# A change to a kernel

A Trainium2 kernel in Tile for eight cores. Each change is traced through the code before it is run; then its result is given, and at the end why.

## The inputs

From the reference program:

~~~python
kernel_name = 'mk_sandwich_d1_jaxref_r8_c51f67'
~~~

The reference program's inputs, by name, type and shape, before any split over the cores:

~~~text
L0_attn_hidden_states: bfloat16 [1, 1024, 256]
L0_attn_q_a_w: bfloat16 [192, 256]
L0_attn_q_a_ln_w: bfloat16 [192]
L0_attn_q_b_w: bfloat16 [3072, 192]
L0_attn_kv_a_w: bfloat16 [1088, 256]
L0_attn_kv_a_ln_w: bfloat16 [64]
L0_attn_kv_b_w: bfloat16 [4096, 64]
L0_attn_o_w: bfloat16 [256, 2048]
L0_attn_sp_q_w: bfloat16 [256, 256]
L0_attn_sp_k_w: bfloat16 [256, 256]
L0_attn_sp_v_w: bfloat16 [256, 256]
L0_attn_sp_o_w: bfloat16 [256, 256]
L0_attn_gate_w: bfloat16 [2, 256]
L0_attn_gate_b: bfloat16 [2]
L0_ffn_up_kernel: bfloat16 [256, 1024]
L0_ffn_up_bias: bfloat16 [1024]
L0_ffn_down_kernel: bfloat16 [1024, 256]
L0_ffn_down_bias: bfloat16 [256]
~~~

## The kernel

This version passes the check below.

~~~python
import numpy as np
import ml_dtypes
from concourse import bass, mybir
BF = mybir.dt.bfloat16
F32 = mybir.dt.float32
I32 = mybir.dt.int32
ACT = mybir.ActivationFunctionType
OP = mybir.AluOpType
AX = mybir.AxisListType
ROWS = ("core_a", "core_b", "hbm")
GROUPS = [list(range(8))]
SC_MAIN = 192.0 ** -0.5
SC_PAT = 0.25
def input_shard_spec():
    return {
        "L0_attn_hidden_states": (None, ROWS, None),
        "L0_attn_q_b_w": (ROWS, None),
        "L0_attn_kv_b_w": (ROWS, None),
        "L0_attn_o_w": (None, ROWS),
        "L0_attn_sp_q_w": (ROWS, None),
        "L0_attn_sp_k_w": (ROWS, None),
        "L0_attn_sp_v_w": (ROWS, None),
        "L0_ffn_up_kernel": (None, ROWS),
        "L0_ffn_down_kernel": (ROWS, None),
    }
def _rope_tables():
    inv = 1.0 / 10000.0 ** (np.arange(0, 64, 2, dtype=np.float32) / 64)
    ang = np.outer(inv, np.arange(1024, dtype=np.float32)).astype(np.float32)
    ang = np.tile(ang, (4, 1)).reshape(128, 2, 512)
    return np.stack([np.cos(ang), np.sin(ang)], 2).astype(ml_dtypes.bfloat16)
def kernel(tc, ins, outs):
    nc = tc.nc
    rope_d = nc.inline_tensor(_rope_tables(), name="rope_tab")
    pid = nc.sync.partition_id()
    with (
        tc.sbuf_pool(name="sb", bufs=1) as sb,
        tc.sbuf_pool(name="pp", bufs=4) as pp,
        tc.psum_pool(name="ps", bufs=3) as ps,
        tc.psum_pool(name="pa", bufs=2) as pa,
        tc.manual_schedule(),
    ):
        _body(tc, nc, ins, outs[0], rope_d, pid, sb, pp, ps, pa)
def _body(tc, nc, ins, out_d, rope_d, pid, sb, pp, ps, pa):
    def s_tile(shape=(128, 2, 512), dt=F32):
        return ps.tile(list(shape), dt, name="s", tag="s")
    def a_tile(shape, dt):
        return pa.tile(shape, dt, name="a", tag="a")
    def T(shape, dt, name):
        return sb.tile(shape, dt, name=name)
    qa = ins["L0_attn_q_a_w"]
    kva = ins["L0_attn_kv_a_w"]
    qb = ins["L0_attn_q_b_w"]
    x = T([128, 256], BF, "x")
    w1 = T([128, 256], BF, "w1")
    w2 = T([128, 256], BF, "w2")
    w3 = T([128, 256], BF, "w3")
    w4 = T([128, 256], BF, "w4")
    qbn = T([128, 2, 192], BF, "qbn")
    qbp = T([128, 192], BF, "qbp")
    kvb = T([128, 4, 64], BF, "kvb")
    lnq = T([128, 2], BF, "lnq")
    lnk = T([128, 1], BF, "lnk")
    gb = T([128, 2], BF, "gb")
    rope = T([128, 2, 2, 512], BF, "rope")
    wq = T([128, 512], BF, "wq")
    ow = T([128, 2, 256], BF, "ow")
    spo = T([128, 2, 256], BF, "spo")
    ubias = T([1, 1024], BF, "ubias")
    dbias = T([1, 256], BF, "dbias")
    nc.scalar.preload_act_table_set("natural_log_exp_and_others")
    nc.sync.dma_start(out=x[:], in_=ins["L0_attn_hidden_states"][0, :, :])
    nc.scalar.dma_start(out=w3[34:66, :], in_=ins["L0_attn_sp_q_w"][:, :])
    nc.scalar.dma_start(out=w3[66:98, :], in_=ins["L0_attn_sp_k_w"][:, :])
    nc.sync.dma_start(out=w1[:], in_=qa[0:128, :])
    nc.scalar.dma_start(out=w2[0:64, :], in_=qa[128:192, :])
    nc.scalar.dma_start(out=w2[64:128, :], in_=kva[0:64, :])
    nc.sync.dma_start(out=w4[:], in_=kva[bass.ds(pid * 128 + 64, 128), :])
    nc.sync.dma_start(out=kvb[:], in_=ins["L0_attn_kv_b_w"][:, :].rearrange("(g d) c -> d g c", g=4))
    qln = ins["L0_attn_q_a_ln_w"]
    kln = ins["L0_attn_kv_a_ln_w"]
    nc.sync.dma_start(out=lnq[:, 0:1], in_=qln[0:128].unsqueeze(1))
    nc.sync.dma_start(out=lnq[0:64, 1:2], in_=qln[128:192].unsqueeze(1))
    nc.sync.dma_start(out=lnk[0:64, :], in_=kln[:].unsqueeze(1))
    nc.sync.dma_start(out=lnk[64:128, :], in_=kln[:].unsqueeze(1))
    for g in range(2):
        nc.sync.dma_start(out=rope[:, g], in_=rope_d[:, g])
    IR = T([128, 256], BF, "IR")
    ident = IR[:, 0:128]
    nc.gpsimd.memset(ident, 0.0)
    nc.gpsimd.affine_select(out=ident, in_=ident, compare_op=OP.not_equal, fill=1.0, base=0,
                            pattern=[[-1, 128]], channel_multiplier=1)
    nc.gpsimd.dma_start(out=w3[0:2, :], in_=ins["L0_attn_gate_w"][:, :])
    nc.gpsimd.dma_start(out=w3[2:34, :], in_=ins["L0_attn_sp_v_w"][:, :])
    nc.gpsimd.dma_start(out=qbn[:], in_=qb[:, :].rearrange("(h r) c -> r h c", h=2)[0:128])
    for hh in range(2):
        nc.gpsimd.dma_start(out=qbp[64 * hh:64 * hh + 64, :], in_=qb[192 * hh + 128:192 * hh + 192, :])
    ones = T([1, 128], BF, "ones")
    eps5 = T([128, 1], F32, "eps5")
    eps6 = T([128, 1], F32, "eps6")
    vown = T([128, 72], BF, "vown")
    PQ = T([128, 2, 1024], BF, "PQ")
    PK = T([128, 1024], BF, "PK")
    pv = T([128, 8, 2, 17], BF, "pv")
    nc.vector.memset(eps5[:], 1e-5)
    nc.vector.memset(eps6[:], 1e-6)
    nc.vector.memset(PK[:], 0.0)
    nc.vector.memset(PQ[:], 0.0)
    idv = ident.rearrange("p (h a b) -> p h a b", h=2, a=2)
    irv = IR[:, 128:256].rearrange("p (h a b) -> p h a b", h=2, a=2)
    nc.vector.tensor_scalar(out=irv[:, :, 0, :], in0=idv[:, :, 1, :], scalar1=-1.0, scalar2=None, op0=OP.mult)
    nc.vector.tensor_copy(irv[:, :, 1, :], idv[:, :, 0, :])
    hm = T([128, 2], F32, "hm")
    nc.vector.tensor_reduce(out=hm[:], in_=ident[:, 0:32].rearrange("p (h d) -> p h d", h=2), axis=AX.X, op=OP.add)
    hT_all = T([128, 8, 2, 128], BF, "hT_all")
    hqT_all = T([128, 8, 2, 128], BF, "hqT_all")
    V = T([128, 8, 72], BF, "V")
    K0 = T([128, 8, 128], BF, "K0")
    K1 = T([128, 8, 128], BF, "K1")
    wovd = T([128, 8, 2, 256], BF, "wovd")
    upq_all = T([128, 8, 2, 128], BF, "upq_all")
    dnq_all = T([128, 8, 256], BF, "dnq_all")
    rc0 = T([128, 8, 64], BF, "rc0")
    rc1 = T([128, 8, 64], BF, "rc1")
    rcp = T([128, 8, 32], BF, "rcp")
    res_all = T([128, 8, 256], BF, "res_all")
    def stats(src, name):
        st = T([128, 6], F32, name + "st")
        mv = T([128, 2], F32, name + "mv")
        rs = T([128, 1], F32, name + "rs")
        nc.vector.bn_stats(out=st[:], in_=src)
        nc.vector.bn_aggr(out=mv[:], in_=st[:])
        nc.scalar.activation(out=rs[:], in_=mv[:, 1:2], func=ACT.Ln, bias=eps5[:])
        nc.scalar.activation(out=rs[:], in_=rs[:], func=ACT.Exp, scale=-0.5)
        return mv, rs
    mv, rs = stats(x[:], "l0")
    h = T([128, 256], BF, "h")
    nc.vector.tensor_scalar(out=h[:], in0=x[:], scalar1=mv[:, 0:1], scalar2=rs[:], op0=OP.subtract, op1=OP.mult)
    wT = T([128, 2, 354], BF, "wT")
    tw = s_tile((128, 2, 512), BF)
    for c in range(2):
        nc.tensor.transpose(tw[:, c, 256:354], w3[0:98, 128 * c:128 * c + 128], ident[0:98, 0:98])
    for c in range(2):
        nc.tensor.transpose(tw[:, c, 0:128], w1[:, 128 * c:128 * c + 128], ident)
    hT = T([128, 2, 128], BF, "hT")
    ht_ps = a_tile([128, 2, 128], BF)
    for c in range(2):
        nc.tensor.transpose(ht_ps[:, c, :], h[:, 128 * c:128 * c + 128], ident)
    nc.vector.tensor_copy(hT[:], ht_ps[:])
    for c in range(2):
        nc.tensor.transpose(tw[:, c, 128:256], w2[:, 128 * c:128 * c + 128], ident)
    cc_ctx = tc.collective(replica_groups=GROUPS, shared_outs=[hT_all[:], hqT_all[:], V[:], K0[64:128], K1[0:64],
                           wovd[:], upq_all[:], dnq_all[:], rc0[:], rc1[:], rcp[:], res_all[:]], sems=10)
    with cc_ctx as cc:
        sems = list(cc.sems)
        def send(dst, src, pat, sem, rearr=False):
            kw = {"rearrange" if rearr else "repeat": pat}
            return cc.remote_dma_broadcast_einops(dst, src, remote_sem=sem, **kw)
        i0 = send(hT_all[:], hT[:], "R p c n -> S p R c n", sems[0])
        nc.scalar.copy(wT[:, :, 256:354], tw[:, :, 256:354])
        nc.vector.tensor_copy(wT[:, :, 0:256], tw[:, :, 0:256])
        nat = a_tile([128, 258], F32)
        for c in range(2):
            nc.tensor.matmul(nat[:], lhsT=hT[:, c, :], rhs=wT[:, c, 0:258], start=(c == 0), stop=(c == 1))
        ss = T([128, 2], F32, "ss")
        junk = T([128, 192], BF, "junk")
        rr = T([128, 2], F32, "rr")
        nc.scalar.activation(out=junk[:], in_=nat[:, 0:192], func=ACT.Square, scale=192.0 ** -0.5, accum_out=ss[:, 0:1])
        nc.scalar.activation(out=junk[:, 0:64], in_=nat[:, 192:256], func=ACT.Square, scale=0.125, accum_out=ss[:, 1:2])
        nc.scalar.activation(out=rr[:], in_=ss[:], func=ACT.Ln, bias=eps6[:])
        nc.scalar.activation(out=rr[:], in_=rr[:], func=ACT.Exp, scale=-0.5)
        wk_ps = s_tile((128, 2, 256), F32)
        for c in range(2):
            nc.tensor.matmul(wk_ps[:, c, :], lhsT=w4[:, 128 * c:128 * c + 128], rhs=IR[:], start=(c == 0), stop=True,
                             skip_group_check=True)
        wk = T([128, 2, 256], BF, "wk")
        nc.scalar.copy(wk[:], wk_ps[:])
        m1 = s_tile()
        for c, n in ((0, 128), (1, 64)):
            cs = slice(128 * c, 128 * c + n)
            for j, hd in enumerate((1, 0)):
                nc.tensor.matmul(m1[0:n, c, 64 * j:64 * j + 64], lhsT=qbn[:, hd, cs], rhs=kvb[:, 2 * hd, :],
                                 start=(j == 0), stop=True, skip_group_check=True)
            nc.tensor.matmul(m1[0:n, c, 128:384], lhsT=qbp[:, cs], rhs=IR[:], start=True, stop=True, skip_group_check=True)
        hq = T([128, 256], BF, "hq")
        hqT = T([128, 2, 128], BF, "hqT")
        cT = T([128, 128], BF, "cT")
        cdup = T([128, 2, 64], BF, "cdup")
        nc.vector.tensor_scalar(out=hq[:], in0=h[:], scalar1=rr[:, 0:1], scalar2=None, op0=OP.mult)
        nc.vector.tensor_scalar(out=cdup[:], in0=nat[:, 192:256].unsqueeze(1).broadcast_to([128, 2, 64]), scalar1=rr[:, 1:2],
                                scalar2=None, op0=OP.mult)
        hq_ps = a_tile([128, 2, 128], BF)
        for c in range(2):
            nc.tensor.transpose(hq_ps[:, c, :], hq[:, 128 * c:128 * c + 128], ident)
        ct_ps = s_tile((128, 128), BF)
        nc.tensor.transpose(ct_ps[:], cdup[:].rearrange("p a b -> p (a b)"), ident)
        nc.vector.tensor_copy(hqT[:], hq_ps[:])
        cc.wait_inc(sems[0], i0, acquire=[hT_all[:]])
        i1 = send(hqT_all[:], hqT[:], "R p c n -> S p R c n", sems[1])
        nc.vector.tensor_scalar(out=cT[:], in0=ct_ps[:], scalar1=lnk[:], scalar2=None, op0=OP.mult)
        i2 = send(K0[64:128], cT[64:128, :], "R p n -> S p R n", sems[2])
        i2 += send(K1[0:64], cT[0:64, :], "R p n -> S p R n", sems[2])
        def proj(dst, wtile, cols, src, g):
            for c in range(2):
                nc.tensor.matmul(dst, lhsT=wtile[:, c, cols], rhs=src[:, 4 * g:4 * g + 4, c, :], start=(c == 0), stop=(c == 1))
        def half(g):
            return slice(512 * g, 512 * g + 512)
        def pq_evac(t, b, g):
            nc.vector.tensor_scalar(out=PQ[0:32, b, half(g)], in0=t, scalar1=hm[0:32, b:b + 1], scalar2=None, op0=OP.mult)
        pt = s_tile()
        proj(pt[0:32, 0, :], wT, slice(290, 322), hT_all, 0)
        proj(pt[0:32, 1, :], wT, slice(322, 354), hT_all, 0)
        pq_evac(pt[0:32, 0, :], 0, 0)
        nc.scalar.copy(PK[0:32, half(0)], pt[0:32, 1, :])
        pq_evac(pt[0:32, 0, :], 1, 0)
        mw = T([128, 2, 384], BF, "mw")
        Wq = T([128, 2, 384], BF, "Wq")
        Q0 = T([128, 1024], BF, "Q0")
        Q1 = T([128, 1024], BF, "Q1")
        owT = T([128, 2, 256], BF, "owT")
        spoT = T([128, 2, 256], BF, "spoT")
        G = T([128, 8, 2], F32, "G")
        ctx = T([128, 2, 8, 64], BF, "ctx")
        ctp = T([128, 8, 32], BF, "ctp")
        def bg_mw():
            for c, n in ((0, 128), (1, 64)):
                nc.vector.tensor_scalar(out=mw[0:n, c, :], in0=m1[0:n, c, 0:384], scalar1=lnq[0:n, c:c + 1], scalar2=None,
                                        op0=OP.mult)
            m2 = s_tile()
            for f in range(2):
                nc.tensor.matmul(m2[:, f, 0:384], lhsT=w1[:, 128 * f:128 * f + 128], rhs=mw[:, 0, :], start=True, stop=False)
                nc.tensor.matmul(m2[:, f, 0:384], lhsT=w2[0:64, 128 * f:128 * f + 128], rhs=mw[0:64, 1, :], start=False, stop=True)
            nc.vector.tensor_copy(Wq[:], m2[:, :, 0:384])
        def bg_pk1():
            t = a_tile([128, 512], F32)
            proj(t[0:32, :], wT, slice(322, 354), hT_all, 1)
            nc.vector.tensor_copy(PK[0:32, half(1)], t[0:32, :])
        def bg_pq1():
            t = s_tile()
            proj(t[0:32, 0, :], wT, slice(290, 322), hT_all, 1)
            pq_evac(t[0:32, 0, :], 0, 1)
            pq_evac(t[0:32, 0, :], 1, 1)
        def bg_pv():
            t = s_tile((128, 8, 2, 16), F32)
            nc.vector.memset(pv[:, :, :, 16:17], 1.0)
            for r in range(8):
                for c in range(2):
                    nc.tensor.matmul(t[:, r], lhsT=hT_all[:, r, c, :], rhs=wT[:, c, 258:290], start=(r == 0 and c == 0),
                                     stop=(c == 1), skip_group_check=True)
            nc.vector.tensor_copy(pv[:, :, :, 0:16], t[:])
        def ropemul(dst0, dst1, t, g, name):
            ra = T([128, 512], BF, f"ra{name}{g}")
            rb = T([128, 512], BF, f"rb{name}{g}")
            nc.vector.tensor_tensor(out=ra[:], in0=t[:, 0, :], in1=rope[:, g, 0, :], op=OP.mult)
            nc.vector.tensor_tensor(out=rb[:], in0=t[:, 1, :], in1=rope[:, g, 1, :], op=OP.mult)
            nc.vector.tensor_tensor(out=dst0, in0=ra[0:64, :], in1=rb[0:64, :], op=OP.add)
            nc.vector.tensor_tensor(out=dst1, in0=ra[64:128, :], in1=rb[64:128, :], op=OP.add)
        def bg_k(g):
            t = s_tile()
            proj(t[:, 0, :], wk, slice(0, 128), hT_all, g)
            proj(t[:, 1, :], wk, slice(128, 256), hT_all, g)
            ropemul(K0[0:64, 4 * g:4 * g + 4, :].rearrange("p a b -> p (a b)"),
                    K1[64:128, 4 * g:4 * g + 4, :].rearrange("p a b -> p (a b)"), t, g, "k")
        def bg_qr(g):
            t = s_tile()
            proj(t[:, 0, :], Wq, slice(128, 256), hqT_all, g)
            proj(t[:, 1, :], Wq, slice(256, 384), hqT_all, g)
            ropemul(Q0[0:64, half(g)], Q1[64:128, half(g)], t, g, "q")
        def bg_ql(g):
            t = s_tile()
            proj(t[:, 0, :], Wq, slice(0, 128), hqT_all, g)
            nc.vector.tensor_copy(Q0[64:128, half(g)], t[64:128, 0, :])
            nc.vector.tensor_copy(Q1[0:64, half(g)], t[0:64, 0, :])
        def bg_gate():
            gt = T([128, 6], F32, "gt")
            nc.vector.tensor_copy(vown[:, 0:64], cdup[:, 0, :])
            nc.vector.memset(vown[:, 64:72], 0.0)
            nc.vector.memset(vown[:, 64:66], 1.0)
            nc.vector.tensor_tensor(out=gt[:, 0:2], in0=gn[:], in1=gb[:], op=OP.add)
            nc.vector.tensor_tensor(out=gt[:, 2:3], in0=gt[:, 1:2], in1=gt[:, 0:1], op=OP.subtract)
            nc.vector.tensor_tensor(out=gt[:, 3:4], in0=gt[:, 0:1], in1=gt[:, 1:2], op=OP.subtract)
            nc.scalar.activation(out=gt[:, 2:4], in_=gt[:, 2:4], func=ACT.Exp)
            nc.vector.tensor_scalar(out=gt[:, 2:4], in0=gt[:, 2:4], scalar1=1.0, scalar2=None, op0=OP.add)
            nc.vector.reciprocal(gt[:, 0:2], gt[:, 2:4])
            nc.vector.tensor_copy(vown[:, 66:68], gt[:, 0:2])
            nc.vector.tensor_tensor(out=vown[:, 68:70], in0=gt[:, 0:2], in1=vown[:, 66:68], op=OP.subtract)
        def bg_bgloads():
            nc.sync.dma_start(out=gb[:], in_=ins["L0_attn_gate_b"][:].unsqueeze(0).broadcast_to([128, 2]))
            nc.sync.dma_start(out=wq[:, 0:256].rearrange("p (c n) -> p c n", c=2),
                              in_=ins["L0_ffn_up_kernel"][:, :].rearrange("(c p) n -> p c n", p=128))
            nc.sync.dma_start(out=wq[:, 256:512], in_=ins["L0_ffn_down_kernel"][:, :])
            nc.sync.dma_start(out=ow[:], in_=ins["L0_attn_o_w"][:, :].rearrange("(c p) n -> p c n", p=128))
            nc.sync.dma_start(out=spo[:], in_=ins["L0_attn_sp_o_w"][:, :].rearrange("(c p) n -> p c n", p=128))
            nc.sync.dma_start(out=ubias[:], in_=ins["L0_ffn_up_bias"][:].unsqueeze(0))
            nc.sync.dma_start(out=dbias[:], in_=ins["L0_ffn_down_bias"][:].unsqueeze(0))
        def bg_owT(src, dst):
            t = s_tile((128, 2, 256), BF)
            for c in range(2):
                for d in range(2):
                    nc.tensor.transpose(t[:, d, 128 * c:128 * c + 128], src[:, c, 128 * d:128 * d + 128], ident)
            nc.vector.tensor_copy(dst[:], t[:])
        wov = T([128, 2, 256], BF, "wov")
        def bg_wov():
            t = s_tile((128, 2, 512), F32)
            for hd in range(2):
                for d in range(2):
                    nc.tensor.matmul(t[64 * d:64 * d + 64, hd, 0:256], lhsT=kvb[:, 2 * hd + 1, :], rhs=owT[:, hd, :],
                                     start=True, stop=True, skip_group_check=True)
            nc.vector.tensor_scalar(out=wov[:], in0=t[:, :, 0:256], scalar1=lnk[:], scalar2=None, op0=OP.mult)
        wt = T([128, 16, 32], BF, "wt")
        am = T([128, 16], F32, "am")
        iv = T([128, 16], F32, "iv")
        xq = T([128, 16, 32], F32, "xq")
        c2 = T([128, 16, 32], F32, "c2")
        c4 = T([128, 16, 32], F32, "c4")
        wqq = T([128, 512], BF, "wqq")
        def bg_quant():
            v = nc.vector
            yield v.transpose(wt[:].rearrange("p a b -> p (a b)"), wq[:])
            yield v.tensor_reduce(out=am[:], in_=wt[:], axis=AX.X, op=OP.max, apply_absolute_value=True)
            v.tensor_scalar(out=am[:], in0=am[:], scalar1=1e-30, scalar2=None, op0=OP.max)
            v.tensor_scalar(out=am[:].bitcast(I32), in0=am[:].bitcast(I32), scalar1=0x7F800000, scalar2=None, op0=OP.bitwise_and)
            v.reciprocal(iv[:], am[:])
            v.tensor_scalar(out=iv[:], in0=iv[:], scalar1=4.0 * (1.0 + 2.0 ** -10), scalar2=None, op0=OP.mult)
            yield v.tensor_scalar(out=am[:], in0=am[:], scalar1=0.25, scalar2=None, op0=OP.mult)
            yield v.tensor_tensor(out=xq[:], in0=wt[:], in1=iv[:].unsqueeze(2).broadcast_to([128, 16, 32]), op=OP.mult)
            yield v.tensor_scalar(out=c2[:], in0=xq[:], scalar1=2.0, scalar2=-2.0, op0=OP.min, op1=OP.max)
            yield v.tensor_scalar(out=c4[:], in0=xq[:], scalar1=4.0, scalar2=-4.0, op0=OP.min, op1=OP.max)
            yield v.tensor_scalar(out=xq[:], in0=xq[:], scalar1=6.0, scalar2=-6.0, op0=OP.min, op1=OP.max)
            yield v.tensor_tensor(out=xq[:], in0=xq[:], in1=c4[:], op=OP.subtract)
            yield v.tensor_tensor(out=c4[:], in0=c4[:], in1=c2[:], op=OP.subtract)
            for t, step in ((c2, 0.5), (c4, 1.0), (xq, 2.0)):
                M = 1.5 * 2.0 ** 23 * step
                yield v.tensor_scalar(out=t[:], in0=t[:], scalar1=M, scalar2=M, op0=OP.add, op1=OP.subtract)
            yield v.tensor_tensor(out=c2[:], in0=c2[:], in1=c4[:], op=OP.add)
            yield v.tensor_tensor(out=c2[:], in0=c2[:], in1=xq[:], op=OP.add)
            yield v.tensor_tensor(out=wt[:], in0=c2[:], in1=am[:].unsqueeze(2).broadcast_to([128, 16, 32]), op=OP.mult)
            yield v.transpose(wqq[:], wt[:].rearrange("p a b -> p (a b)"))
        K0f = K0[:].rearrange("p a b -> p (a b)")
        K1f = K1[:].rearrange("p a b -> p (a b)")
        P = lambda g: [("p", g, b, kp) for kk in (0, 2) for b in range(2) for kp in (kk, kk + 1)]
        M = lambda g, b: [("m", g, b, kp) for kp in range(4)]
        steps = P(0) + M(0, 0) + P(1) + M(1, 0) + M(0, 1) + M(1, 1)
        accs = {}
        used = set()
        def s_mm(st):
            kind, g, b, kp = st
            t = s_tile()
            kk, qq = (((K0f, Q0[:]), (K1f, Q1[:]))[b] if kind == "m" else (PK[:], PQ[:, b, :]))
            for j in range(2):
                kt = 2 * kp + j
                nc.tensor.matmul(t[:, j, :], lhsT=kk[:, 128 * kt:128 * kt + 128], rhs=qq[:, half(g)], start=True, stop=True)
            p = pp.tile([128, 2, 512], BF, name="p", tag="p")
            nc.scalar.activation(out=p[:], in_=t[:], func=ACT.Exp, scale=(SC_PAT if kind == "p" else SC_MAIN))
            return p
        def acc_of(kind, g, b):
            key = (g, 0 if kind == "p" else b)
            if key not in accs:
                accs[key] = a_tile([128, 512], F32)
            return key, accs[key]
        def pv_mm(st, p):
            kind, g, b, kp = st
            key, acc = acc_of(kind, g, b)
            for j in range(2):
                kt = 2 * kp + j
                for qt in range(4):
                    if kind == "m":
                        o = acc[:, 136 + 65 * qt:136 + 65 * qt + 65]
                        v = V[:, kt, 0:65]
                    else:
                        o = acc[:, 68 * b + 17 * qt:68 * b + 17 * qt + 17]
                        v = pv[:, kt, b, :]
                    nc.tensor.matmul(o, lhsT=p[:, j, 128 * qt:128 * qt + 128], rhs=v, start=(key not in used),
                                     stop=(kt == 7), skip_group_check=True)
                    used.add(key)
        def fin_p(g):
            acc = accs[(g, 0)]
            a = acc[:, 0:136].rearrange("p (b q c) -> p b q c", b=2, c=17)
            rl = T([128, 2, 4], F32, f"rlp{g}")
            nc.vector.reciprocal(rl[:], a[:, :, :, 16])
            for b in range(2):
                nc.vector.tensor_tensor(out=rl[:, b, :], in0=rl[:, b, :], in1=G[:, 4 * g:4 * g + 4, 1], op=OP.mult)
                nc.vector.tensor_tensor(out=ctp[:, 4 * g:4 * g + 4, 16 * b:16 * b + 16], in0=a[:, b, :, 0:16],
                                        in1=rl[:, b, :].unsqueeze(2).broadcast_to([128, 4, 16]), op=OP.mult)
        def fin_m(g, b):
            acc = accs[(g, b)]
            a = acc[:, 136:396].rearrange("p (q c) -> p q c", c=65)
            rl = T([128, 4], F32, f"rlm{g}{b}")
            nc.vector.reciprocal(rl[:], a[:, :, 64])
            nc.vector.tensor_tensor(out=rl[:], in0=rl[:], in1=G[:, 4 * g:4 * g + 4, 0], op=OP.mult)
            nc.vector.tensor_tensor(out=ctx[:, b, 4 * g:4 * g + 4, :], in0=a[:, :, 0:64],
                                    in1=rl[:].unsqueeze(2).broadcast_to([128, 4, 64]), op=OP.mult)
        gn = T([128, 2], F32, "gn")
        nc.vector.tensor_copy(gn[:], nat[:, 256:258])
        qz = bg_quant()
        def quant(n):
            for _ in range(n):
                next(qz, None)
        t3 = {}
        def pair_copy():
            w = wovd[64:128].rearrange("p (i a) b n -> p i a b n", a=2)
            nc.vector.tensor_copy(w[:, :, 0], w[:, :, 1])
        cxT = T([128, 10, 128], BF, "cxT")
        def tr4(src, n, k):
            t = s_tile((128, 4, 128), BF)
            for j in range(n):
                nc.tensor.transpose(t[:, j, :], src(j), ident)
            return t
        W = {}
        def ev_p0():
            W["i1"] = i1
            cc.wait_inc(sems[1], i1, acquire=[hqT_all[:]])
            cc.wait_inc(sems[2], i2, acquire=[K0[64:128], K1[0:64]])
        def ev_v():
            W["i3"] = send(V[:], vown[:], "R p n -> S p R n", sems[3])
        def ev_vw():
            cc.wait_inc(sems[3], W["i3"], acquire=[V[:]])
        def ev_G():
            nc.vector.tensor_tensor(out=G[:], in0=V[:, :, 66:68], in1=V[:, :, 68:70], op=OP.add)
        def ev_wov():
            W["i4"] = send(wovd[:], wov[:], "R p b n -> S p R b n", sems[4])
            cc.wait_inc(sems[4], W["i4"], acquire=[wovd[:]])
        def ev_quant():
            i = send(upq_all[:], wqq[:, 0:256].rearrange("p (c n) -> p c n", c=2), "R p c n -> S p R c n", sems[5])
            i += send(dnq_all[:], wqq[:, 256:512], "R p n -> S p R n", sems[5])
            cc.wait_inc(sems[5], i, acquire=[upq_all[:], dnq_all[:]])
        def ev_ctp():
            i = send(rcp[:], ctp[:], "R p S f -> S p R f", sems[6], True)
            cc.wait_inc(sems[6], i, acquire=[rcp[:]])
        def ev_c0():
            i = send(rc0[:], ctx[:, 0], "R p S f -> S p R f", sems[7], True)
            cc.wait_inc(sems[7], i, acquire=[rc0[:]])
        def tr_p():
            t = tr4(lambda j: rcp[:, 4 * j:4 * j + 4, :].rearrange("p a b -> p (a b)"), 2, 0)
            nc.vector.tensor_copy(cxT[:, 8:10, :], t[:, 0:2, :])
        def tr_0():
            t = tr4(lambda j: rc0[:, 2 * j:2 * j + 2, :].rearrange("p a b -> p (a b)"), 4, 0)
            nc.vector.tensor_copy(cxT[:, 0:4, :], t[:])
        after_s = {
            0: [bg_pv, bg_bgloads],
            1: [bg_pk1, ev_p0],
            2: [bg_mw],
            3: [lambda: bg_k(0)],
            4: [lambda: bg_qr(0), bg_gate, ev_v],
            5: [lambda: bg_ql(0), ev_vw],
            6: [lambda: bg_k(1), ev_G],
            8: [bg_pq1],
            9: [lambda: bg_qr(1)],
            10: [lambda: bg_ql(1)],
            12: [lambda: bg_owT(ow, owT), lambda: quant(2)],
            13: [lambda: bg_owT(spo, spoT), lambda: quant(2)],
            14: [bg_wov, ev_wov, lambda: quant(1)],
            15: [lambda: quant(3)],
            16: [lambda: quant(3)],
            17: [lambda: quant(3)],
            18: [lambda: quant(3)],
            19: [lambda: quant(9), ev_quant],
        }
        after_pv = {
            7: [lambda: fin_p(0)],
            11: [lambda: fin_m(0, 0)],
            19: [lambda: fin_p(1), ev_ctp],
            23: [lambda: fin_m(1, 0), ev_c0],
            25: [pair_copy, tr_p],
            26: [tr_0],
            27: [lambda: fin_m(0, 1)],
            31: [lambda: fin_m(1, 1)],
        }
        pend = []
        for n, st in enumerate(steps):
            p = s_mm(st)
            pend.append((n, st, p))
            for f in after_s.get(n, ()):
                f()
            if len(pend) > 2:
                m, a, b = pend.pop(0)
                pv_mm(a, b)
                for f in after_pv.get(m, ()):
                    f()
        for m, a, b in pend:
            pv_mm(a, b)
            for f in after_pv.get(m, ()):
                f()
        i = send(rc1[:], ctx[:, 1], "R p S f -> S p R f", sems[8], True)
        att = s_tile((128, 512), F32)
        at = att[:, 0:256]
        for r in range(2):
            nc.tensor.matmul(at, lhsT=cxT[:, 8 + r, :], rhs=spoT[:, r, :], start=(r == 0), stop=False)
        for r in range(4):
            nc.tensor.matmul(at, lhsT=cxT[:, r, :], rhs=wovd[:, 2 * r, 0, :], start=False, stop=False)
        cc.wait_inc(sems[8], i, acquire=[rc1[:]])
        t1 = tr4(lambda j: rc1[:, 2 * j:2 * j + 2, :].rearrange("p a b -> p (a b)"), 4, 0)
        nc.vector.tensor_copy(cxT[:, 4:6, :], t1[:, 0:2, :])
        nc.scalar.copy(cxT[:, 6:8, :], t1[:, 2:4, :])
        for r in range(4):
            nc.tensor.matmul(at, lhsT=cxT[:, 4 + r, :], rhs=wovd[:, 2 * r, 1, :], start=False, stop=(r == 3))
        mv1, rs1 = stats(at, "l1")
        y1 = T([128, 256], F32, "y1")
        nc.vector.scalar_tensor_tensor(out=y1[:], in0=at, scalar=rs1[:], in1=x[:], op0=OP.mult, op1=OP.add)
        mv2, rs2 = stats(y1[:], "l2")
        nc.scalar.preload_act_table_set("gelu_apprx_tanh_and_others")
        h2 = T([128, 256], BF, "h2")
        nc.vector.tensor_scalar(out=h2[:], in0=y1[:], scalar1=mv2[:, 0:1], scalar2=rs2[:], op0=OP.subtract, op1=OP.mult)
        nc.vector.memset(ones[:], 1.0)
        up = s_tile()
        upf = up[:].rearrange("p a (b n) -> p (a b) n", n=128)
        for f in range(8):
            nc.tensor.matmul(upf[:, f, :], lhsT=ubias[:, 128 * f:128 * f + 128], rhs=ones[:], start=(f % 4 == 0), stop=False,
                             skip_group_check=True)
        dn = s_tile((128, 512), F32)
        dno = dn[:, 0:256]
        nc.tensor.matmul(dno, lhsT=ones[:], rhs=dbias[:], start=True, stop=False)
        h2T = T([128, 2, 128], BF, "h2T")
        h2_ps = a_tile([128, 2, 128], BF)
        for c in range(2):
            nc.tensor.transpose(h2_ps[:, c, :], h2[:, 128 * c:128 * c + 128], ident)
        nc.vector.tensor_copy(h2T[:], h2_ps[:])
        nm = T([128, 1], F32, "nm")
        x2 = T([128, 256], F32, "x2")
        nc.vector.tensor_tensor(out=nm[:], in0=mv1[:, 0:1], in1=rs1[:], op=OP.mult)
        nc.vector.tensor_scalar(out=x2[:], in0=y1[:], scalar1=nm[:], scalar2=None, op0=OP.subtract)
        gT = T([128, 8, 128], BF, "gT")
        for a in range(2):
            for f in range(4 * a, 4 * a + 4):
                for c in range(2):
                    nc.tensor.matmul(upf[:, f, :], lhsT=upq_all[:, f, c, :], rhs=h2T[:, c, :], start=False, stop=(c == 1),
                                     skip_group_check=True)
            nc.scalar.activation(out=gT[:, 4 * a:4 * a + 4, :], in_=upf[:, 4 * a:4 * a + 4, :], func=ACT.Gelu_apprx_tanh)
        nc.scalar.preload_act_table_set("natural_log_exp_and_others")
        for f in range(8):
            nc.tensor.matmul(dno, lhsT=gT[:, f, :], rhs=dnq_all[:, f, :], start=False, stop=(f == 7))
        mv3, rs3 = stats(dno, "l3")
        e3 = T([128, 256], F32, "e3")
        res = T([128, 256], BF, "res")
        nc.vector.tensor_scalar(out=e3[:], in0=dno, scalar1=mv3[:, 0:1], scalar2=None, op0=OP.subtract)
        nc.vector.scalar_tensor_tensor(out=res[:], in0=e3[:], scalar=rs3[:], in1=x2[:], op0=OP.mult, op1=OP.add)
        i = send(res_all[:], res[:], "R p n -> S p R n", sems[9])
        cc.wait_inc(sems[9], i, acquire=[res_all[:]])
    nc.sync.dma_start(out=out_d[0, :, :].rearrange("(r p) d -> p r d", p=128), in_=res_all[:])
~~~

## The check

Each version is built for the chip and then run in the instruction-level simulator with its race detector on. The run must end, and the outputs must be finite and agree with the reference within bounds. A version can fail by a data race, a semaphore race, a deadlock, NaN or inf, wrong values, a read of memory that it has not written, or a refusal by the build. The simulator fills memory that was never written with NaN and refuses most reads of bytes that still belong to an earlier tile. Tile gives a tile its slot at its first write; tiles of one tag take their slots in the order in which the code first writes them, while other ready work may be reordered; a deadlock over slots is found when the kernel is built.

## Change 1, to the kernel above

~~~diff
--- before.py
+++ after.py
@@ -74,7 +74,6 @@
     nc.sync.dma_start(out=w1[:], in_=qa[0:128, :])
     nc.scalar.dma_start(out=w2[0:64, :], in_=qa[128:192, :])
     nc.scalar.dma_start(out=w2[64:128, :], in_=kva[0:64, :])
-    nc.sync.dma_start(out=w4[:], in_=kva[bass.ds(pid * 128 + 64, 128), :])
     nc.sync.dma_start(out=kvb[:], in_=ins["L0_attn_kv_b_w"][:, :].rearrange("(g d) c -> d g c", g=4))
     qln = ins["L0_attn_q_a_ln_w"]
     kln = ins["L0_attn_kv_a_ln_w"]
@@ -82,6 +81,7 @@
     nc.sync.dma_start(out=lnq[0:64, 1:2], in_=qln[128:192].unsqueeze(1))
     nc.sync.dma_start(out=lnk[0:64, :], in_=kln[:].unsqueeze(1))
     nc.sync.dma_start(out=lnk[64:128, :], in_=kln[:].unsqueeze(1))
+    nc.sync.dma_start(out=w4[:], in_=kva[bass.ds(pid * 128 + 64, 128), :])
     for g in range(2):
         nc.sync.dma_start(out=rope[:, g], in_=rope_d[:, g])
     IR = T([128, 256], BF, "IR")
@@ -94,6 +94,11 @@
     nc.gpsimd.dma_start(out=qbn[:], in_=qb[:, :].rearrange("(h r) c -> r h c", h=2)[0:128])
     for hh in range(2):
         nc.gpsimd.dma_start(out=qbp[64 * hh:64 * hh + 64, :], in_=qb[192 * hh + 128:192 * hh + 192, :])
+    zt = T([128, 512], BF, "zt")
+    nc.vector.memset(zt[:], 0.0)
+    def warm(t, k, n=256):
+        for _ in range(k):
+            nc.tensor.matmul(t, lhsT=zt[:, 0:128], rhs=zt[:, 0:n], start=True, stop=True, skip_group_check=True)
     ones = T([1, 128], BF, "ones")
     eps5 = T([128, 1], F32, "eps5")
     eps6 = T([128, 1], F32, "eps6")
@@ -103,8 +108,10 @@
     pv = T([128, 8, 2, 17], BF, "pv")
     nc.vector.memset(eps5[:], 1e-5)
     nc.vector.memset(eps6[:], 1e-6)
+    nc.vector.memset(ones[:], 1.0)
     nc.vector.memset(PK[:], 0.0)
     nc.vector.memset(PQ[:], 0.0)
+    nc.vector.memset(pv[:, :, :, 16:17], 1.0)
     idv = ident.rearrange("p (h a b) -> p h a b", h=2, a=2)
     irv = IR[:, 128:256].rearrange("p (h a b) -> p h a b", h=2, a=2)
     nc.vector.tensor_scalar(out=irv[:, :, 0, :], in0=idv[:, :, 1, :], scalar1=-1.0, scalar2=None, op0=OP.mult)
@@ -137,6 +144,9 @@
     nc.vector.tensor_scalar(out=h[:], in0=x[:], scalar1=mv[:, 0:1], scalar2=rs[:], op0=OP.subtract, op1=OP.mult)
     wT = T([128, 2, 354], BF, "wT")
     tw = s_tile((128, 2, 512), BF)
+    m1 = s_tile()
+    dz = a_tile([128, 512], F32)
+    warm(dz[:, 0:512], 7, 512)
     for c in range(2):
         nc.tensor.transpose(tw[:, c, 256:354], w3[0:98, 128 * c:128 * c + 128], ident[0:98, 0:98])
     for c in range(2):
@@ -148,6 +158,12 @@
     nc.vector.tensor_copy(hT[:], ht_ps[:])
     for c in range(2):
         nc.tensor.transpose(tw[:, c, 128:256], w2[:, 128 * c:128 * c + 128], ident)
+    for c, n in ((0, 128), (1, 64)):
+        cs = slice(128 * c, 128 * c + n)
+        for j, hd in enumerate((1, 0)):
+            nc.tensor.matmul(m1[0:n, c, 64 * j:64 * j + 64], lhsT=qbn[:, hd, cs], rhs=kvb[:, 2 * hd, :],
+                             start=(j == 0), stop=True, skip_group_check=True)
+        nc.tensor.matmul(m1[0:n, c, 128:384], lhsT=qbp[:, cs], rhs=IR[:], start=True, stop=True, skip_group_check=True)
     cc_ctx = tc.collective(replica_groups=GROUPS, shared_outs=[hT_all[:], hqT_all[:], V[:], K0[64:128], K1[0:64],
                            wovd[:], upq_all[:], dnq_all[:], rc0[:], rc1[:], rcp[:], res_all[:]], sems=10)
     with cc_ctx as cc:
@@ -157,10 +173,14 @@
             return cc.remote_dma_broadcast_einops(dst, src, remote_sem=sem, **kw)
         i0 = send(hT_all[:], hT[:], "R p c n -> S p R c n", sems[0])
         nc.scalar.copy(wT[:, :, 256:354], tw[:, :, 256:354])
+        lnqf = T([128, 1], F32, "lnqf")
         nc.vector.tensor_copy(wT[:, :, 0:256], tw[:, :, 0:256])
-        nat = a_tile([128, 258], F32)
+        nc.vector.tensor_copy(lnqf[:], lnq[:, 0:1])
+        mw = T([128, 2, 384], BF, "mw")
+        nc.scalar.mul(mw[:, 0, :], m1[:, 0, 0:384], lnqf[:])
+        nat = s_tile((128, 512), F32)
         for c in range(2):
-            nc.tensor.matmul(nat[:], lhsT=hT[:, c, :], rhs=wT[:, c, 0:258], start=(c == 0), stop=(c == 1))
+            nc.tensor.matmul(nat[:, 0:258], lhsT=hT[:, c, :], rhs=wT[:, c, 0:258], start=(c == 0), stop=(c == 1))
         ss = T([128, 2], F32, "ss")
         junk = T([128, 192], BF, "junk")
         rr = T([128, 2], F32, "rr")
@@ -168,19 +188,23 @@
         nc.scalar.activation(out=junk[:, 0:64], in_=nat[:, 192:256], func=ACT.Square, scale=0.125, accum_out=ss[:, 1:2])
         nc.scalar.activation(out=rr[:], in_=ss[:], func=ACT.Ln, bias=eps6[:])
         nc.scalar.activation(out=rr[:], in_=rr[:], func=ACT.Exp, scale=-0.5)
-        wk_ps = s_tile((128, 2, 256), F32)
-        for c in range(2):
-            nc.tensor.matmul(wk_ps[:, c, :], lhsT=w4[:, 128 * c:128 * c + 128], rhs=IR[:], start=(c == 0), stop=True,
-                             skip_group_check=True)
-        wk = T([128, 2, 256], BF, "wk")
-        nc.scalar.copy(wk[:], wk_ps[:])
-        m1 = s_tile()
-        for c, n in ((0, 128), (1, 64)):
-            cs = slice(128 * c, 128 * c + n)
-            for j, hd in enumerate((1, 0)):
-                nc.tensor.matmul(m1[0:n, c, 64 * j:64 * j + 64], lhsT=qbn[:, hd, cs], rhs=kvb[:, 2 * hd, :],
-                                 start=(j == 0), stop=True, skip_group_check=True)
-            nc.tensor.matmul(m1[0:n, c, 128:384], lhsT=qbp[:, cs], rhs=IR[:], start=True, stop=True, skip_group_check=True)
+        nc.vector.tensor_scalar(out=mw[0:64, 1, :], in0=m1[0:64, 1, 0:384], scalar1=lnq[0:64, 1:2], scalar2=None, op0=OP.mult)
+        cc.wait_inc(sems[0], i0, acquire=[hT_all[:]])
+        def proj(dst, wtile, cols, src, g):
+            for c in range(2):
+                nc.tensor.matmul(dst, lhsT=wtile[:, c, cols], rhs=src[:, 4 * g:4 * g + 4, c, :], start=(c == 0), stop=(c == 1))
+        def half(g):
+            return slice(512 * g, 512 * g + 512)
+        def pq_evac(t, b, g):
+            nc.vector.tensor_scalar(out=PQ[0:32, b, half(g)], in0=t, scalar1=hm[0:32, b:b + 1], scalar2=None, op0=OP.mult)
+        warm(dz[:, 0:256], 2)
+        hqct = s_tile((128, 3, 128), BF)
+        pqt = a_tile([128, 512], F32)
+        pkt = a_tile([128, 512], F32)
+        proj(pqt[0:32, :], wT, slice(290, 322), hT_all, 0)
+        pq_evac(pqt[0:32, :], 0, 0)
+        proj(pkt[0:32, :], wT, slice(322, 354), hT_all, 0)
+        nc.scalar.copy(PK[0:32, half(0)], pkt[0:32, :])
         hq = T([128, 256], BF, "hq")
         hqT = T([128, 2, 128], BF, "hqT")
         cT = T([128, 128], BF, "cT")
@@ -188,32 +212,23 @@
         nc.vector.tensor_scalar(out=hq[:], in0=h[:], scalar1=rr[:, 0:1], scalar2=None, op0=OP.mult)
         nc.vector.tensor_scalar(out=cdup[:], in0=nat[:, 192:256].unsqueeze(1).broadcast_to([128, 2, 64]), scalar1=rr[:, 1:2],
                                 scalar2=None, op0=OP.mult)
-        hq_ps = a_tile([128, 2, 128], BF)
+        gn = T([128, 2], F32, "gn")
+        nc.vector.tensor_copy(gn[:], nat[:, 256:258])
         for c in range(2):
-            nc.tensor.transpose(hq_ps[:, c, :], hq[:, 128 * c:128 * c + 128], ident)
-        ct_ps = s_tile((128, 128), BF)
-        nc.tensor.transpose(ct_ps[:], cdup[:].rearrange("p a b -> p (a b)"), ident)
-        nc.vector.tensor_copy(hqT[:], hq_ps[:])
-        cc.wait_inc(sems[0], i0, acquire=[hT_all[:]])
+            nc.tensor.transpose(hqct[:, c, :], hq[:, 128 * c:128 * c + 128], ident)
+        nc.tensor.transpose(hqct[:, 2, :], cdup[:].rearrange("p a b -> p (a b)"), ident)
+        m2 = s_tile()
+        for f in range(2):
+            nc.tensor.matmul(m2[:, f, 0:384], lhsT=w1[:, 128 * f:128 * f + 128], rhs=mw[:, 0, :], start=True, stop=False)
+            nc.tensor.matmul(m2[:, f, 0:384], lhsT=w2[0:64, 128 * f:128 * f + 128], rhs=mw[0:64, 1, :], start=False, stop=True)
+        nc.vector.tensor_copy(hqT[:], hqct[:, 0:2, :])
         i1 = send(hqT_all[:], hqT[:], "R p c n -> S p R c n", sems[1])
-        nc.vector.tensor_scalar(out=cT[:], in0=ct_ps[:], scalar1=lnk[:], scalar2=None, op0=OP.mult)
+        nc.vector.tensor_scalar(out=cT[:], in0=hqct[:, 2, :], scalar1=lnk[:], scalar2=None, op0=OP.mult)
         i2 = send(K0[64:128], cT[64:128, :], "R p n -> S p R n", sems[2])
         i2 += send(K1[0:64], cT[0:64, :], "R p n -> S p R n", sems[2])
-        def proj(dst, wtile, cols, src, g):
-            for c in range(2):
-                nc.tensor.matmul(dst, lhsT=wtile[:, c, cols], rhs=src[:, 4 * g:4 * g + 4, c, :], start=(c == 0), stop=(c == 1))
-        def half(g):
-            return slice(512 * g, 512 * g + 512)
-        def pq_evac(t, b, g):
-            nc.vector.tensor_scalar(out=PQ[0:32, b, half(g)], in0=t, scalar1=hm[0:32, b:b + 1], scalar2=None, op0=OP.mult)
-        pt = s_tile()
-        proj(pt[0:32, 0, :], wT, slice(290, 322), hT_all, 0)
-        proj(pt[0:32, 1, :], wT, slice(322, 354), hT_all, 0)
-        pq_evac(pt[0:32, 0, :], 0, 0)
-        nc.scalar.copy(PK[0:32, half(0)], pt[0:32, 1, :])
-        pq_evac(pt[0:32, 0, :], 1, 0)
-        mw = T([128, 2, 384], BF, "mw")
         Wq = T([128, 2, 384], BF, "Wq")
+        nc.scalar.copy(Wq[:], m2[:, :, 0:384])
+        pq_evac(pqt[0:32, :], 1, 0)
         Q0 = T([128, 1024], BF, "Q0")
         Q1 = T([128, 1024], BF, "Q1")
         owT = T([128, 2, 256], BF, "owT")
@@ -221,15 +236,13 @@
         G = T([128, 8, 2], F32, "G")
         ctx = T([128, 2, 8, 64], BF, "ctx")
         ctp = T([128, 8, 32], BF, "ctp")
-        def bg_mw():
-            for c, n in ((0, 128), (1, 64)):
-                nc.vector.tensor_scalar(out=mw[0:n, c, :], in0=m1[0:n, c, 0:384], scalar1=lnq[0:n, c:c + 1], scalar2=None,
-                                        op0=OP.mult)
-            m2 = s_tile()
-            for f in range(2):
-                nc.tensor.matmul(m2[:, f, 0:384], lhsT=w1[:, 128 * f:128 * f + 128], rhs=mw[:, 0, :], start=True, stop=False)
-                nc.tensor.matmul(m2[:, f, 0:384], lhsT=w2[0:64, 128 * f:128 * f + 128], rhs=mw[0:64, 1, :], start=False, stop=True)
-            nc.vector.tensor_copy(Wq[:], m2[:, :, 0:384])
+        wk = T([128, 2, 256], BF, "wk")
+        def bg_wk():
+            t = s_tile((128, 2, 256), F32)
+            for c in range(2):
+                nc.tensor.matmul(t[:, c, :], lhsT=w4[:, 128 * c:128 * c + 128], rhs=IR[:], start=(c == 0), stop=True,
+                                 skip_group_check=True)
+            nc.vector.tensor_copy(wk[:], t[:])
         def bg_pk1():
             t = a_tile([128, 512], F32)
             proj(t[0:32, :], wT, slice(322, 354), hT_all, 1)
@@ -240,8 +253,7 @@
             pq_evac(t[0:32, 0, :], 0, 1)
             pq_evac(t[0:32, 0, :], 1, 1)
         def bg_pv():
-            t = s_tile((128, 8, 2, 16), F32)
-            nc.vector.memset(pv[:, :, :, 16:17], 1.0)
+            t = a_tile((128, 8, 2, 16), F32)
             for r in range(8):
                 for c in range(2):
                     nc.tensor.matmul(t[:, r], lhsT=hT_all[:, r, c, :], rhs=wT[:, c, 258:290], start=(r == 0 and c == 0),
@@ -252,8 +264,8 @@
             rb = T([128, 512], BF, f"rb{name}{g}")
             nc.vector.tensor_tensor(out=ra[:], in0=t[:, 0, :], in1=rope[:, g, 0, :], op=OP.mult)
             nc.vector.tensor_tensor(out=rb[:], in0=t[:, 1, :], in1=rope[:, g, 1, :], op=OP.mult)
-            nc.vector.tensor_tensor(out=dst0, in0=ra[0:64, :], in1=rb[0:64, :], op=OP.add)
-            nc.vector.tensor_tensor(out=dst1, in0=ra[64:128, :], in1=rb[64:128, :], op=OP.add)
+            nc.gpsimd.tensor_tensor(out=dst0, in0=ra[0:64, :], in1=rb[0:64, :], op=OP.add)
+            nc.gpsimd.tensor_tensor(out=dst1, in0=ra[64:128, :], in1=rb[64:128, :], op=OP.add)
         def bg_k(g):
             t = s_tile()
             proj(t[:, 0, :], wk, slice(0, 128), hT_all, g)
@@ -339,7 +351,7 @@
         K1f = K1[:].rearrange("p a b -> p (a b)")
         P = lambda g: [("p", g, b, kp) for kk in (0, 2) for b in range(2) for kp in (kk, kk + 1)]
         M = lambda g, b: [("m", g, b, kp) for kp in range(4)]
-        steps = P(0) + M(0, 0) + P(1) + M(1, 0) + M(0, 1) + M(1, 1)
+        steps = P(0) + P(1) + M(0, 0) + M(1, 0) + M(0, 1) + M(1, 1)
         accs = {}
         used = set()
         def s_mm(st):
@@ -389,8 +401,6 @@
             nc.vector.tensor_tensor(out=rl[:], in0=rl[:], in1=G[:, 4 * g:4 * g + 4, 0], op=OP.mult)
             nc.vector.tensor_tensor(out=ctx[:, b, 4 * g:4 * g + 4, :], in0=a[:, :, 0:64],
                                     in1=rl[:].unsqueeze(2).broadcast_to([128, 4, 64]), op=OP.mult)
-        gn = T([128, 2], F32, "gn")
-        nc.vector.tensor_copy(gn[:], nat[:, 256:258])
         qz = bg_quant()
         def quant(n):
             for _ in range(n):
@@ -436,33 +446,30 @@
             t = tr4(lambda j: rc0[:, 2 * j:2 * j + 2, :].rearrange("p a b -> p (a b)"), 4, 0)
             nc.vector.tensor_copy(cxT[:, 0:4, :], t[:])
         after_s = {
-            0: [bg_pv, bg_bgloads],
-            1: [bg_pk1, ev_p0],
-            2: [bg_mw],
-            3: [lambda: bg_k(0)],
-            4: [lambda: bg_qr(0), bg_gate, ev_v],
-            5: [lambda: bg_ql(0), ev_vw],
-            6: [lambda: bg_k(1), ev_G],
-            8: [bg_pq1],
-            9: [lambda: bg_qr(1)],
-            10: [lambda: bg_ql(1)],
-            12: [lambda: bg_owT(ow, owT), lambda: quant(2)],
-            13: [lambda: bg_owT(spo, spoT), lambda: quant(2)],
-            14: [bg_wov, ev_wov, lambda: quant(1)],
-            15: [lambda: quant(3)],
-            16: [lambda: quant(3)],
-            17: [lambda: quant(3)],
-            18: [lambda: quant(3)],
-            19: [lambda: quant(9), ev_quant],
+            1: [bg_pv, bg_pk1, bg_bgloads],
+            2: [bg_wk, bg_gate, ev_p0, ev_v],
+            4: [bg_pq1],
+            5: [lambda: bg_k(0)],
+            6: [lambda: bg_qr(0)],
+            8: [lambda: bg_ql(0)],
+            9: [ev_vw, ev_G, lambda: bg_k(1)],
+            11: [lambda: bg_qr(1)],
+            13: [lambda: bg_ql(1), lambda: quant(2)],
+            15: [lambda: bg_owT(ow, owT), lambda: quant(2)],
+            17: [lambda: bg_owT(spo, spoT), lambda: quant(2)],
+            18: [bg_wov, ev_wov, lambda: quant(1)],
+            19: [lambda: quant(3)],
+            20: [lambda: quant(3)],
+            21: [lambda: quant(3)],
+            22: [lambda: quant(9), ev_quant],
         }
         after_pv = {
             7: [lambda: fin_p(0)],
-            11: [lambda: fin_m(0, 0)],
-            19: [lambda: fin_p(1), ev_ctp],
+            15: [lambda: fin_p(1), ev_ctp],
+            19: [lambda: fin_m(0, 0)],
             23: [lambda: fin_m(1, 0), ev_c0],
             25: [pair_copy, tr_p],
-            26: [tr_0],
-            27: [lambda: fin_m(0, 1)],
+            27: [tr_0, lambda: fin_m(0, 1)],
             31: [lambda: fin_m(1, 1)],
         }
         pend = []
@@ -488,11 +495,14 @@
         for r in range(4):
             nc.tensor.matmul(at, lhsT=cxT[:, r, :], rhs=wovd[:, 2 * r, 0, :], start=False, stop=False)
         cc.wait_inc(sems[8], i, acquire=[rc1[:]])
-        t1 = tr4(lambda j: rc1[:, 2 * j:2 * j + 2, :].rearrange("p a b -> p (a b)"), 4, 0)
-        nc.vector.tensor_copy(cxT[:, 4:6, :], t1[:, 0:2, :])
-        nc.scalar.copy(cxT[:, 6:8, :], t1[:, 2:4, :])
+        dz2 = s_tile((128, 512), F32)
+        warm(dz2[:, 0:512], 5, 512)
+        for e, eng in ((0, nc.vector.tensor_copy), (1, nc.scalar.copy)):
+            t1 = tr4(lambda j: rc1[:, 4 * e + 2 * j:4 * e + 2 * j + 2, :].rearrange("p a b -> p (a b)"), 2, 0)
+            eng(cxT[:, 4 + 2 * e:6 + 2 * e, :], t1[:, 0:2, :])
         for r in range(4):
             nc.tensor.matmul(at, lhsT=cxT[:, 4 + r, :], rhs=wovd[:, 2 * r, 1, :], start=False, stop=(r == 3))
+        warm(dz2[:, 0:512], 6, 512)
         mv1, rs1 = stats(at, "l1")
         y1 = T([128, 256], F32, "y1")
         nc.vector.scalar_tensor_tensor(out=y1[:], in0=at, scalar=rs1[:], in1=x[:], op0=OP.mult, op1=OP.add)
@@ -500,17 +510,15 @@
         nc.scalar.preload_act_table_set("gelu_apprx_tanh_and_others")
         h2 = T([128, 256], BF, "h2")
         nc.vector.tensor_scalar(out=h2[:], in0=y1[:], scalar1=mv2[:, 0:1], scalar2=rs2[:], op0=OP.subtract, op1=OP.mult)
-        nc.vector.memset(ones[:], 1.0)
-        up = s_tile()
-        upf = up[:].rearrange("p a (b n) -> p (a b) n", n=128)
+        ups = [a_tile([128, 4, 128], F32), a_tile([128, 4, 128], F32)]
         for f in range(8):
-            nc.tensor.matmul(upf[:, f, :], lhsT=ubias[:, 128 * f:128 * f + 128], rhs=ones[:], start=(f % 4 == 0), stop=False,
-                             skip_group_check=True)
+            nc.tensor.matmul(ups[f // 4][:, f % 4, :], lhsT=ubias[:, 128 * f:128 * f + 128], rhs=ones[:], start=(f % 4 == 0),
+                             stop=False, skip_group_check=True)
         dn = s_tile((128, 512), F32)
         dno = dn[:, 0:256]
         nc.tensor.matmul(dno, lhsT=ones[:], rhs=dbias[:], start=True, stop=False)
         h2T = T([128, 2, 128], BF, "h2T")
-        h2_ps = a_tile([128, 2, 128], BF)
+        h2_ps = s_tile((128, 2, 128), BF)
         for c in range(2):
             nc.tensor.transpose(h2_ps[:, c, :], h2[:, 128 * c:128 * c + 128], ident)
         nc.vector.tensor_copy(h2T[:], h2_ps[:])
@@ -522,9 +530,9 @@
         for a in range(2):
             for f in range(4 * a, 4 * a + 4):
                 for c in range(2):
-                    nc.tensor.matmul(upf[:, f, :], lhsT=upq_all[:, f, c, :], rhs=h2T[:, c, :], start=False, stop=(c == 1),
+                    nc.tensor.matmul(ups[a][:, f - 4 * a, :], lhsT=upq_all[:, f, c, :], rhs=h2T[:, c, :], start=False, stop=(c == 1),
                                      skip_group_check=True)
-            nc.scalar.activation(out=gT[:, 4 * a:4 * a + 4, :], in_=upf[:, 4 * a:4 * a + 4, :], func=ACT.Gelu_apprx_tanh)
+            nc.scalar.activation(out=gT[:, 4 * a:4 * a + 4, :], in_=ups[a][:], func=ACT.Gelu_apprx_tanh)
         nc.scalar.preload_act_table_set("natural_log_exp_and_others")
         for f in range(8):
             nc.tensor.matmul(dno, lhsT=gT[:, f, :], rhs=dnq_all[:, f, :], start=False, stop=(f == 7))
~~~

### Trace

1. Hunks in order.
- The `w4` load moves after the `lnk` loads on the sync queue.
- `zt` (1 KiB per partition) and helper `warm` are new.
- Memsets of `ones` and of `pv[:, :, :, 16:17]` move up.
- `m1` (tag s) and `dz` (tag a) appear early, with seven warm matmuls. The `m1` matmuls move ahead of the collective.
- `lnqf` is new. `mw` is split between ScalarE and VectorE. `nat` moves from tag a to tag s.
- `wait_inc(sems[0])` moves ahead of `hq`. `pt` becomes `pqt` and `pkt` (tag a). `hq_ps` and `ct_ps` merge into `hqct` (tag s).
- `m2` and `Wq` move inline. `bg_wk` replaces the early wk block. `bg_pv` uses tag a.
- The two adds of `ropemul` move to gpsimd.
- `steps`, `after_s` and `after_pv` are reordered.
- The tail gains `dz2`, two `t1` tiles, `ups` in tag a and `h2_ps` in tag s.

2. PSUM space. Tag s has 3 slots of at most 128×2×512 fp32, 4 KiB, so six banks. Tag a has 2 slots of 2 KiB, so two banks. The new a tiles are `dz`, `pqt` and `pkt` at 2 KiB, `bg_pv` at 8·2·16·4 = 1024 bytes, and each of `ups` at 4·128·4 = 2048 bytes. Eight banks in all, so the widths fit.

3. Tag a at the start. First writes are `dz` (seven warms), `ht_ps`, `pqt`, `pkt`. `dz` is touched again by `warm(dz[:, 0:256], 2)`. Does `pqt` need a slot that frees only later? That warm precedes `proj(pqt...)` in PE order, and `ht_ps` frees at the `hT` copy, which the send of `hT` and everything after follow. Both slots free before either new tile. `bg_pv` and `bg_pk1` at n=1 then need `pqt` and `pkt` released: their last readers are `pq_evac(pqt[0:32, :], 1, 0)` and the scalar copy to `PK`, both written before the step loop.

4. Tag s at the start. First writes are `tw`, `m1`, `nat`, `hqct`, `m2`, then the score tile of step 0. `tw` is last read by the `wT` copies, `m1` by the two `mw` writes, `nat` by the squares, `cdup` and `gn`. Each of those stands before the tile that takes over the slot, so three slots suffice.

5. Values of the moved block. `m1` reads `qbn`, `qbp`, `kvb` and `IR`, all loaded or written above it. In bank c, j=0 has start, j=1 finds clear bits and overwrites columns 64:128. The third matmul clears bits again but leaves data. `mw[:, 0, :]` is `m1` times `lnqf`, an fp32 copy of `lnq[:, 0:1]` made on VectorE before it. The ScalarE scale as a [128,1] operand is a form the Trainium skill's ScalarE page states. `mw[0:64, 1, :]` uses `lnq[0:64, 1:2]`, loaded for exactly those rows. `m2` reads only those parts.

6. `hqct` holds three bf16 transposes in one bank. They never accumulate, so cleared bits do no harm. Slices 0:2 go to `hqT`, slice 2 to `cT`, as before. `gn` reads `nat[:, 256:258]`, inside the 258 columns written; `wT` columns 256:258 come from the scalar copy.

7. Step numbering: P(0) 0–7, P(1) 8–15, M(0,0) 16–19, M(1,0) 20–23, M(0,1) 24–27, M(1,1) 28–31. At trip n the `after_s` work runs, then `pv_mm` of n−2.
- Trip 0 and 1: `PK` half 0, `PQ` b=0 half 0. Trip 2 needs b=1 half 0, evacuated before the loop. Trip 4 is kp=2, keys in half 1: `bg_pk1` ran at n=1. Trip 8 needs `PQ` half 1: `bg_pq1` at n=4.
- `pv_mm` of step 0 runs at n=2; `bg_pv` ran at n=1 and column 16 was set early.
- Trip 16 needs all of K0 (n=5 and 9) and Q0 half 0 (n=6 and 8). Trip 20 needs half 1 (n=11 and 13).
- `fin_p(0)` runs at n=9 after `ev_G` of that same trip, which precedes it. `bg_gate` at n=2 reads `gb`, loaded by `bg_bgloads` at n=1, and `ev_v` follows it.
- `bg_wk` at n=2 precedes `bg_k(0)` at n=5.
None reads ahead of its writer.

8. Accumulators. Key (0,0) lives from n=2 to `fin_m(0, 0)` after pv 19; key (1,0) from n=10 to pv 23. Both a slots are held, so is any other a tile first written between? After n=1 none is. Key (0,1) starts at pv 24 with (0,0) free, key (1,1) at pv 28 with (1,0) free. `ups` follow `fin_m(0, 1)` and `fin_m(1, 1)`. In each key only the first matmul starts; the m columns 136:396 find clear bits and overwrite, although P(1) now lies between.

9. Quant: the generator has 16 yields. Calls give 2+2+2+1+3+3+3 = 16 before the final 9, so `wqq` is complete at `ev_quant`. `owT` at 15 precedes `bg_wov` at 18; `ev_ctp` follows both `fin_p`; `tr_0` at pv 27 follows `ev_c0` at pv 23.

10. The gpsimd adds. `ra`, `rb`, `K0`, `K1`, `Q0`, `Q1` are in SBUF, so the no-PSUM rule of the Trainium skill's PSUM page is met; the PSUM reads stay on VectorE. Inputs and outputs are on the same partitions, 0:64 or 64:128. Remote writes to K0 cover 64:128 and to K1 0:64, disjoint from the adds. Consumers on PE are tracked by Tile.

11. Tail slots. `att` stays live to `y1`, `dz2` to the second warm. The two `t1` tiles must share the third slot. Could the second need `att`'s slot by rotation and hang? Slots come from a free pool; the passing version also keeps `m1` live across `ct_ps`, `pt` and three score tiles, which a strict rotation would not permit. The first `t1` frees at its VectorE copy, earlier in order, so the second proceeds. `dn` and `h2_ps` come after `y1` and after the second warm.

12. Tail values. `t1` e=1, j=1 reads rc1 rows 6:8 into `cxT` 7, matching the former index. `ups[a][:, f - 4 * a, :]` covers 0..3, started at f=0 and f=4, one bank each, so Gelu on `ups[0]` and PE on `ups[1]` are in separate banks. `at` accumulates in its own bank while warm writes another.

13. Semaphores. Each of sems 0 to 9 keeps its one group of sends and one wait; `ev_vw` is only later. Each wait still follows its own core's send, so no cycle among cores appears.

14. Small risk: `a_tile((128, 8, 2, 16), F32)` passes a tuple where lists were passed; the builder's view is not printed. The riskiest new access is the second `t1` transpose with `att` and `dz2` held, closed by `eng(cxT[:, 4 + 2 * e:6 + 2 * e, :], t1[:, 0:2, :])` freeing the first. The forecast is a pass.

Verdict before the run: it passes the check (chance of passing: 86 in 100).

### Result

The version passed the check.

## Why change 1 passed

A near version read memory that it had not written, or went out of bounds:

~~~text
concourse.bass_interp.WorkerFailure: Worker process crashed during simulation: 1 (exit code 1), 3 (exit code 1), 4 (exit code 1), 5 (exit code 1), 6 (exit code 1), 7 (exit code 1), 8 (exit code 1)
Worker 1 raised RuntimeError: Attempt to read data for sbuf tensor G_281 (id: 66) accessed memory that's uninitialized
(The other workers' errors are in this exception's `raised`, and on stderr.)
~~~

From that version to this one:

~~~diff
--- before.py
+++ after.py
@@ -453,6 +453,5 @@
             6: [lambda: bg_qr(0)],
             8: [lambda: bg_ql(0)],
-            9: [lambda: bg_k(1)],
-            10: [ev_vw, ev_G],
+            9: [ev_vw, ev_G, lambda: bg_k(1)],
             11: [lambda: bg_qr(1)],
             13: [lambda: bg_ql(1), lambda: quant(2)],
~~~

The easiest break is the read of `G` in `fin_p(0)`. The loop pops a step once `len(pend) > 2`, so the pop of m=7 comes at n=9, and `7: [lambda: fin_p(0)]` then reads `G[:, 4 * g:4 * g + 4, 1]`. Within a trip the `after_s` work is written before `pv_mm` and `after_pv`. The line `9: [ev_vw, ev_G, lambda: bg_k(1)]` therefore writes `G` in the same trip, just ahead of its first reader.

The near version had `10: [ev_vw, ev_G]`, one trip later: `fin_p(0)` at n=9 came first in program order and read a tile that nothing had written. Its message names exactly that tile: "sbuf tensor G_281 … accessed memory that's uninitialized". Those entries are the only difference between the two versions.

`ev_vw` has to stand before `ev_G` as well. Here `cc.wait_inc` only declares the count, and the later read of `V` in `ev_G` is what waits for it. `ev_v` has sent `vown` at n=2. In the kernel before the change, `ev_G` stood at n=6, three trips before the same reader.

The deciding rule comes from the code and the message: a tile's writer must precede its first reader in the order written.

On a chip. No chip run of this version is shown, and a pass in the simulator leaves that open.

The trace in hindsight. The forecast was right. Step 7 decided it: "`fin_p(0)` runs at n=9 after `ev_G` of that same trip", which is the one fact that separates this version from the near one. Step 7 also has a false clause: "Trip 16 needs all of K0". Trip 16 is kp=0 and reads kt 0 and 1, so columns 0:256; the second half of K0 is first read at trip 18, and n=9 still precedes it. The recount of 16 generator yields and 2+2+2+1+3+3+3 calls holds. Step 11 argued from the older kernel's slot use that slots come from a free pool; the pass agrees. The result settles step 14's doubt: the build accepted `a_tile((128, 8, 2, 16), F32)`.

To carry over. When work is moved between trips of a software-pipelined schedule, convert each delayed callback to its real trip (here m+2) and check that every tile it reads is written in an earlier trip, or earlier within the same one.
